# A change to a kernel

A Trainium2 kernel in Tile. Each change is traced through the code before it is run; then its result is given, and at the end why.

## The inputs

From the reference program:

~~~python
kernel_name = 'mk_conv_seq_d1_conv_nhwc256_79adce'
def setup_inputs(seed: int = 0):
    np.random.seed(seed)
    _w = jnp.asarray
    def _rec_inputs():
        import jax
        import jax.numpy as jnp
        _gk = jax.random.key(seed)
        x = -0.0002928 + 1 * jax.random.normal(jax.random.fold_in(_gk, 1), (4, 64, 64, 256), jnp.float32)
        return x
    x = _rec_inputs()
    def _L0_conv_setup():
        import jax, jax.numpy as jnp
        import numpy as np
        key = jax.random.key(seed)
        ks = jax.random.split(key, 8)
        B, W, H, C = (4, 64, 64, 256)
        C2 = C // 2
        s = 0.05
        x = jax.random.normal(ks[0], (B, W, H, C), dtype=jnp.float32)
        Wq = jax.random.normal(ks[1], (C, C2), dtype=jnp.float32) * s
        bq = jax.random.normal(ks[2], (C2,), dtype=jnp.float32) * s
        Wk = jax.random.normal(ks[3], (C, C2), dtype=jnp.float32) * s
        bk = jax.random.normal(ks[4], (C2,), dtype=jnp.float32) * s
        Wv = jax.random.normal(ks[5], (C, C), dtype=jnp.float32) * s
        bv = jax.random.normal(ks[6], (C,), dtype=jnp.float32) * s
        gamma = jnp.array([0.5], dtype=jnp.float32)
        return {'x': x, 'Wq': Wq, 'bq': bq, 'Wk': Wk, 'bk': bk, 'Wv': Wv, 'bv': bv, 'gamma': gamma}
    _L0_conv_all = _L0_conv_setup()
    _L0_conv_in = {k: v for k, v in _L0_conv_all.items() if k in ('Wq', 'bq', 'Wk', 'bk', 'Wv', 'bv', 'gamma', )}
    del _L0_conv_all
    return {
        "x": x,
        "L0_conv_Wq": _L0_conv_in["Wq"],
        "L0_conv_bq": _L0_conv_in["bq"],
        "L0_conv_Wk": _L0_conv_in["Wk"],
        "L0_conv_bk": _L0_conv_in["bk"],
        "L0_conv_Wv": _L0_conv_in["Wv"],
        "L0_conv_bv": _L0_conv_in["bv"],
        "L0_conv_gamma": _L0_conv_in["gamma"],
    }
~~~

## The kernel

This version passes the check below.

~~~python
from contextlib import ExitStack
from itertools import cycle
import concourse.bass as bass
import concourse.tile as tile
from concourse import mybir
from concourse.masks import make_identity
from concourse._compat import with_exitstack
F32 = mybir.dt.float32
F32R = mybir.dt.float32r
I32 = mybir.dt.int32
AF = mybir.ActivationFunctionType
ALU = mybir.AluOpType
AX = mybir.AxisListType
PSUM = bass.MemoryType.PSUM
DRAM = bass.MemoryType.DRAM
@with_exitstack
def kernel_body(
    ctx: ExitStack,
    tc: tile.TileContext,
    x: bass.AP,
    wq: bass.AP,
    bq: bass.AP,
    wk: bass.AP,
    bk: bass.AP,
    wv: bass.AP,
    bv: bass.AP,
    gamma: bass.AP,
    out: bass.AP,
):
    nc = tc.nc
    B, W, H, C = x.shape
    P = 128
    N = W * H
    C2 = C // 2
    NM = N // P
    KC = C // P
    NI = NM // 2
    Z_LOW, Z_HIGH = 2.0**-60, 2.0**80
    assert (C, C2, N, KC) == (256, P, 4096, 2)
    def columns(t, nb):
        return t.rearrange("b w h c -> b (w h c)").rearrange(
            "b (a s g f) -> b g a s f", a=P, s=2, f=nb
        )
    XB = 256
    xv = columns(x, XB)
    const = ctx.enter_context(tc.tile_pool(name="const", bufs=1))
    E = 2.0**-12
    UPPER = 1.0 - 2.0**-13
    REST = 1.0 / (1.0 + E)
    NB = 512
    NJ = NB // P
    NG = N // NB
    NU = NM // 2
    STEPS = NG * NU
    LOOK = 2
    xg, og = columns(x, NB), columns(out, NB)
    ident = const.tile([P, P], F32, name="ident")
    ones_r = const.tile([P, P], F32R, name="ones")
    ones = ones_r.bitcast(F32)
    again = const.tile([P, 1], I32, name="again")
    gam3 = const.tile([P, 3], F32, name="gam")
    gam, gam1, gam2 = (gam3[:, i : i + 1] for i in range(3))
    zs = const.tile([P, 1], F32, name="zs")
    rall = const.tile([P, B * NG, NJ], F32, name="rall")
    bias = const.tile([P, 2 * C2], F32, name="bias")
    bvs = const.tile([P, KC], F32, name="bvs")
    with ExitStack() as fast:
        fast.enter_context(tc.manual_schedule())
        pool = lambda name, bufs, **kw: fast.enter_context(
            tc.tile_pool(name=name, bufs=bufs, **kw)
        )
        qkv = pool("qkv", 1)
        ppool = pool("ppool", 2)
        work = pool("work", 2)
        kpool = pool("kpool", 3)
        dram = pool("dram", 2, space=DRAM)
        ps_e = pool("ps_e", 2, space=PSUM)
        ps_p = pool("ps_p", 1, space=PSUM)
        ps_o = pool("ps_o", 1, space=PSUM)
        vall = qkv.tile([P, NU, 2, 3, C], F32R, tag="v", name="v")
        wf = qkv.tile([P, 2, 3, KC, C], F32R, tag="wf", name="wf")
        zd = dram.tile([B * NG, P, NB], F32, tag="zd", name="zd", bufs=1)
        rd = dram.tile([B * NG, NB], F32, tag="rd", name="rd", bufs=1)
        xs4 = work.tile([P, 4, 2, XB], F32, tag="o", name="xs", bufs=1)
        raw = ppool.tile([P, 2, KC, C], F32, tag="x", name="raw")
        scaled = ppool.tile([P, 2, KC, C], F32, tag="x", name="scaled")
        nc.sync.dma_start(raw[:, 0, :, C2:], wk.rearrange("(k p) d -> p k d", p=P))
        nc.scalar.dma_start(raw[:, 0, :, :C2], wq.rearrange("(k p) d -> p k d", p=P))
        for s, engine in enumerate((nc.sync, nc.scalar)):
            engine.dma_start(xs4[:, 0, s], xv[0, 0][:, s])
        nc.sync.dma_start(raw[:, 1], wv.rearrange("(k p) e -> p k e", p=P))
        nc.gpsimd.memset(zs, 1.0)
        for eh in range(KC):
            nc.gpsimd.dma_start(bvs[:, eh : eh + 1], bv[eh * P : (eh + 1) * P].unsqueeze(1))
        rows = work.tile([P, XB], F32, tag="pf", name="rows")[:1]
        make_identity(nc, ident)
        nc.vector.tensor_scalar(ones_r, zs.to_broadcast([P, P]), 1.0, None, ALU.mult)
        nc.scalar.dma_start(rows[:, :C2], bq.unsqueeze(0))
        nc.scalar.dma_start(rows[:, C2:], bk.unsqueeze(0))
        nc.scalar.activation(zs, zs, AF.Exp)
        wp = ps_e.tile([P, P], F32, tag="e", name="wp")
        def warm(times):
            for _ in range(times):
                nc.tensor.matmul(wp, ones, ones, start=True, stop=True)
        warm(6)
        nc.gpsimd.dma_start(gam, gamma.partition_broadcast(P))
        qd, kf, vf, units, loads, now = {}, {}, {}, {}, {}, {}
        active, stores, xloads = [], [], []
        def proceed():
            for pieces in list(active):
                if next(pieces, StopIteration) is StopIteration:
                    active.remove(pieces)
        def split(h, l, d, y, two=False):
            nc.scalar.activation(h, y, AF.Identity, scale=UPPER * E)
            yield
            if two:
                nc.vector.scalar_tensor_tensor(
                    l, h.bitcast(F32), -1.0 / E, y, ALU.mult, ALU.add
                )
                nc.gpsimd.tensor_tensor(d, l.bitcast(F32), h.bitcast(F32), ALU.subtract)
                yield
                return
            for t, f in ((d, 1.0 / E + 1.0), (l, 1.0 / E)):
                nc.vector.scalar_tensor_tensor(t, h.bitcast(F32), -f, y, ALU.mult, ALU.add)
                yield
        def weights(w):
            y, c = scaled[:, w], E ** -(w + 1)
            engine = nc.gpsimd if w else nc.vector
            engine.tensor_scalar(y, raw[:, w], c, None, ALU.mult)
            h, l, d = (wf[:, w, f] for f in range(3))
            nc.scalar.activation(h, raw[:, w], AF.Identity, scale=UPPER * c)
            yield
            nc.vector.scalar_tensor_tensor(d, h.bitcast(F32), 1.0 + E, y, ALU.mult, ALU.subtract)
            yield
            nc.vector.tensor_tensor(l, y, h.bitcast(F32), ALU.subtract)
            yield
        def image(b):
            for g in range(NG):
                qd[b, g] = dram.tile([P, NJ, 3, P], F32, tag=f"qd{g}", name=f"qd_{b}_{g}")
            for t in range(NU):
                kf[b, t] = dram.tile([P, 2, 3, P], F32, tag=f"kf{t}", name=f"kf_{b}_{t}")
                vf[b, t] = dram.tile([P, 2, 3, C], F32, tag=f"vf{t}", name=f"vf_{b}_{t}")
        def bank(name, shape, b, ring):
            if b:
                tile_ = spare(name, shape)
                now["turn"] += 1
                return tile_
            pool, tag = next(rings[ring])
            return pool.tile(shape, F32, tag=tag, name=name)
        def spare(name, shape):
            pool, tag = now["banks"][now["turn"] % len(now["banks"])]
            return pool.tile(shape, F32, tag=tag, name=name)
        def x_pieces(t, b, i):
            pieces = xv[b, i].rearrange("(c j) s (k q i) -> q k j s c i", j=32, k=KC, q=4)
            for q in range(4):
                for k in range(KC):
                    to = t[q * 32 : (q + 1) * 32, k * XB : (k + 1) * XB]
                    yield to.rearrange("j (s c i) -> j s c i", s=2, c=4), pieces[q, k]
        BLOCKS = (8, 11, 14)
        def load_x(b, i):
            if b == B or i >= NI:
                return
            if b == 0:
                t = xs4[:, i % 4]
                if i in BLOCKS:
                    t = t.rearrange("p s f -> p (s f)")
                    for to, pieces in x_pieces(t, b, i):
                        nc.sync.dma_start(to, pieces)
                elif i:
                    nc.sync.dma_start(t, xv[b, i])
                loads["x", b, i] = t
                return
            pair = work.tile([P, 2, 2, XB], F32, tag="xd", name=f"x_{b}_{i}", bufs=1)
            for u in range(2):
                raw_x = pair[:, u].rearrange("p s f -> p (s f)")
                xloads.extend(x_pieces(raw_x, b, i + u))
                loads["x", b, i + u] = raw_x
        def transposed(b, i):
            xs = loads.pop(("x", b, i))
            tp = units["xt", b, i] = bank(f"xt_{b}_{i}", [P, KC, 2, P], b, 0)
            if b or i in BLOCKS:
                nc.vector.transpose(tp.rearrange("p k s a -> p (k s a)"), xs)
                return
            for k in range(KC):
                for s in range(2):
                    nc.tensor.transpose(tp[:, k, s, :], xs[:, s, k * P : (k + 1) * P], ident)
        def x_forms(b, i):
            y = units.pop(("xt", b, i))
            if b == 0:
                if i % 3 < 2:
                    f = ppool.tile([P, 3, KC, 2, P], F32R, tag="ld", name=f"xf_{b}_{i}")
                else:
                    f = work.tile([P, 4, KC, 2, P], F32R, tag="xf", name=f"xf_{b}_{i}", bufs=1)
                f = [f[:, j] for j in range(3)]
            else:
                if i % 2 == 0:
                    shape = [P, 2, KC, 2, 2, P]
                    f = work.tile(shape, F32R, tag="xf", name=f"xf_{b}_{i}", bufs=1)
                    d = work.tile([P, *shape[2:]], F32R, tag="xd", name=f"xd_{b}_{i}", bufs=1)
                    now["xf"] = [f[:, 0], f[:, 1], d]
                f = [y_[:, :, i % 2] for y_ in now["xf"]]
            units["xf", b, i] = f
            yield from split(*f, y, b == 0 and i > 1)
        def products(b, i, w, fs):
            xf = units["xf", b, i]
            if fs[0] == 2:
                ring = 1
                if b == 0 and w and i >= NI - 2:
                    ring = 0
                    next(rings[1])
                units[w, b, i] = bank(f"qv{w}_{b}_{i}", [P, 2, C], b, ring)
            to = units[w, b, i]
            for s in range(2):
                for f in fs:
                    for k in range(KC):
                        if w:
                            left, right = wf[:, 1, f, k, s * P : (s + 1) * P], xf[f][:, k]
                        else:
                            left, right = xf[f][:, k, s, :], wf[:, 0, f, k]
                        nc.tensor.matmul(
                            to[:, s, :],
                            left,
                            right.rearrange("p s a -> p (s a)") if w else right,
                            start=(f == 2 and s == k == 0),
                            stop=(f == 1 and k == KC - 1),
                            skip_group_check=True,
                        )
        def products_v(b, i, eh, fs):
            xf = now["xf"]
            if fs[0] == 2:
                units["v", b, i, eh] = bank(f"v{eh}_{b}_{i}", [P, 2, C], b, 1)
            to = units["v", b, i, eh]
            for f in fs:
                for k in range(KC):
                    nc.tensor.matmul(
                        to.rearrange("p u c -> p (u c)"),
                        wf[:, 1, f, k, eh * P : (eh + 1) * P],
                        xf[f][:, k].rearrange("p u s a -> p (u s a)"),
                        start=(f == 2 and k == 0),
                        stop=(f == 1 and k == KC - 1),
                        skip_group_check=True,
                    )
        def seed_qk(b, i):
            y = units[0, b, i]
            nc.vector.scalar_tensor_tensor(
                y, y, REST, bias.unsqueeze(1).to_broadcast([P, 2, C]), ALU.mult, ALU.add
            )
        def seed_v(i):
            y = units[1, 0, i]
            for eh in range(KC):
                nc.scalar.activation(
                    y[:, eh, :], y[:, eh, :], AF.Identity, bias=bvs[:, eh : eh + 1], scale=REST
                )
        def seed_v_pair(b, i, eh):
            y = units["v", b, i, eh]
            nc.scalar.activation(y, y, AF.Identity, bias=bvs[:, eh : eh + 1], scale=REST)
        def qk_forms(b, i):
            y = units.pop((0, b, i)).rearrange("p s (w a) -> p s w a", w=2)
            if b == 0 and i % 3 == 2:
                f = f3
            else:
                f = work.tile([P, 2, 2, 3, P], F32R, tag="pf", name=f"f_{b}_{i}")
            h = f[:, :, :, 0, :]
            nc.scalar.activation(h, y, AF.Identity, scale=UPPER / 64)
            yield
            for j, s, op in ((1, -64.0, ALU.add), (2, 64.0 * (1.0 + E), ALU.subtract)):
                nc.vector.scalar_tensor_tensor(
                    f[:, :, :, j, :], h.bitcast(F32), s, y, ALU.mult, op
                )
                yield
            for s in range(2):
                stores.append((kf[b, i // 2 + NU // 2 * s][:, i % 2], f[:, s, 1]))
                if b or s or i >= NJ:
                    stores.append((qd[b, i // NJ + NG // 2 * s][:, i % NJ], f[:, s, 0]))
                else:
                    stores.append((loads["q", 0, 0][:, i], f[:, s, 0]))
        def v_forms(i):
            y = units.pop((1, 0, i))
            units.pop(("xf", 0, i))
            yield from split(*(vall[:, i, :, f] for f in range(3)), y, i < NI - 2)
        def v_pair_forms(b, i, eh):
            y = units.pop(("v", b, i, eh))
            f = work.tile([P, 2, 3, C], F32R, tag="pf", name=f"vf{eh}_{b}_{i}")
            yield from split(*(f[:, :, j] for j in range(3)), y)
            for u in range(2):
                stores.append((vf[b, i + u][:, eh], f[:, u]))
        def store():
            for to, f in stores:
                if to.dtype == F32R:
                    nc.gpsimd.dma_start(to, f)
                else:
                    nc.sync.dma_start(to, f.bitcast(F32))
            stores.clear()
        def load_v(b, t, i):
            nc.gpsimd.dma_start(vall[:, t, i], vf[b, t][:, i])
        def q_tile(g, name, dtype=F32R):
            return work.tile([P, NJ, 3, P], dtype, tag=f"q{g % 2}", name=name, bufs=1)
        def load_q(b, g):
            loads["q", b, g] = q_tile(g, f"q_{b}_{g}")
            nc.gpsimd.dma_start(loads["q", b, g], qd[b, g])
        def load_k(n):
            b, u = divmod(n, STEPS)
            if b < B:
                t = kpool.tile([P, 2, 3, P], F32R, tag="k", name=f"k_{b}_{u}")
                nc.gpsimd.dma_start(t, kf[b, u % NU])
                loads["k", n] = t
        def forms(n, i, f):
            b, u = divmod(n, STEPS)
            return loads["k", n][:, i, f, :], loads["q", b, u // NU][:, :, f, :]
        def cross(n):
            if n >= B * STEPS:
                return
            for i in range(2):
                e = units["e", n, i] = ps_e.tile([P, NB], F32, tag="e", name=f"e_{n}_{i}")
                nc.tensor.matmul(e, *forms(n, i, 2), start=True, stop=False, skip_group_check=True)
                nc.scalar.mul(e, e, -REST)
        def energy(n):
            if n >= B * STEPS:
                return
            if n % NU:
                x = ppool.tile([P, 2, NB], F32, tag="x", name=f"x_{n}")
            else:
                x = ppool.tile([P, 2, NB], F32, tag="s", name=f"s_{n // NU}")
            units[n] = x
            for i in range(2):
                e = units.pop(("e", n, i))
                for f in range(2):
                    nc.tensor.matmul(
                        e, *forms(n, i, f), start=False, stop=(f == 1), skip_group_check=True
                    )
                nc.scalar.activation(x[:, i, :], e, AF.Exp, scale=(1.0 + E) ** 3 / E)
        def upper(n):
            if n >= B * STEPS:
                return
            h = ppool.tile([P, 2, NB], F32R, tag="h", name=f"h_{n}", bufs=3)
            nc.scalar.activation(h, units[n], AF.Identity, scale=UPPER)
            units[n] = units[n], h
        def halves(n):
            if n >= B * STEPS:
                return
            x, h = units[n]
            def summed():
                if n % NU:
                    s = now["s"]
                    nc.vector.tensor_tensor(s, s, x, ALU.add)
                else:
                    now["s"] = x
            def whole():
                s = now["sum"] = now["s"]
                nc.vector.tensor_tensor(s[:, 0, :], s[:, 0, :], s[:, 1, :], ALU.add)
            after = 0 < n < 5
            if not after:
                summed()
            if n % NU == NU - 1:
                whole()
            ld = ppool.tile([P, 2, 2, NB], F32R, tag="ld", name=f"ld_{n}")
            l, d = ld[:, 0], ld[:, 1]
            nc.vector.tensor_tensor(l, x, h.bitcast(F32), ALU.subtract)
            nc.vector.scalar_tensor_tensor(
                d, h.bitcast(F32), 1.0 + E, x, ALU.mult, ALU.subtract
            )
            if n == 2:
                next(vs)
                next(vs, None)
            if after:
                summed()
            units[n] = h, l, d
        def attend(n, j, order=(0, 1, 2)):
            t = n % NU
            if t == 0:
                for i, c in enumerate("ab"):
                    pool, tag = ps_o, f"{c}{j}"
                    if j and n >= (B - 1) * STEPS and n // NU % 2 == 0:
                        pool, tag = now["banks"][i]
                    now[c, j] = pool.tile([P, NB], F32, tag=tag, name=f"{c}{j}_{n // NU}")
            for f in order:
                to = now["ab"[f == 2], j]
                for i in (1, 0) if f == 1 else (0, 1):
                    nc.tensor.matmul(
                        to,
                        vall[:, t, i, f, j * P : (j + 1) * P],
                        units[n][f][:, i, :],
                        start=(t == 0 and i == 0 and f != 1),
                        stop=(t == NU - 1 and f != 0 and i == f // 2),
                        skip_group_check=True,
                    )
        def emptied(n, j, banks=None, only=None, vector=False):
            if j == 0:
                now["o"] = work.tile([P, 2, 2, NB], F32, tag="o", name=f"o_{n // NU}", bufs=1)
            for c, scale in enumerate((gam2, gam1)):
                if only in (None, c):
                    y = banks[c] if banks else now["ab"[c], j]
                    to = now["o"][:, c, j, :]
                    if vector:
                        nc.vector.tensor_scalar(to, y, scale, None, ALU.mult)
                    else:
                        nc.scalar.activation(to, y, AF.Identity, scale=scale)
        def finish(n, o, s):
            b, g = divmod(n, NG)
            r4 = rall[:, n, :]
            nc.sync.dma_start(zd[n], s[:, 0, :])
            yield
            y = q_tile(n, f"y_{n}", F32).rearrange("p j f a -> p (j f) a")
            for j in range(NJ):
                nc.sync.dma_start(
                    y[j * 32 : (j + 1) * 32, :NJ],
                    zd[n].rearrange("(a p) (j c) -> j p a c", p=32, j=NJ)[j],
                )
            for _ in range(3):
                yield
            nc.gpsimd.dma_start(o[:, 0], o[:, 1], accum_op=ALU.add)
            for _ in range(3):
                yield
            nc.vector.tensor_reduce(
                y[:, 4].rearrange("p (f c) -> p c f", f=NJ),
                y[:, :NJ].rearrange("p a (c f) -> p c f a", f=NJ),
                AX.X,
                ALU.add,
            )
            nc.vector.transpose(y[:, 5], y[:, 4])
            nc.vector.tensor_reduce(r4, y[:, 5].rearrange("p (f c) -> p f c", f=NJ), AX.X, ALU.add)
            nc.vector.reciprocal(r4, r4)
            nc.sync.dma_start(rd[n, :].rearrange("(p j) -> p j", j=NJ), r4)
            yield
            r = o[:, 1, 0]
            nc.sync.dma_start(r, rd[n, :].partition_broadcast(P))
            yield
            yield
            nc.vector.tensor_tensor(
                o[:, 0], o[:, 0], r.unsqueeze(1).to_broadcast([P, 2, NB]), ALU.mult
            )
            yield
            nc.gpsimd.dma_start(o[:, 0], xg[b, g], accum_op=ALU.add)
            for _ in range(3):
                yield
            nc.sync.dma_start(og[b, g], o[:, 0])
        def inside(ok, r):
            nc.vector.tensor_scalar(ok, r, 1.0 / Z_HIGH, None, ALU.is_ge)
            nc.vector.scalar_tensor_tensor(ok, r, 1.0 / Z_LOW, ok, ALU.is_le, ALU.mult)
        def finish_last(n, xr):
            b, g = B - 1, NG - 1
            S = now["sum"][:, 0, :]
            zp = ps_e.tile([P, NJ, 2], F32, tag="e", name="zp")
            for j in range(NJ):
                nc.tensor.matmul(
                    zp[:, j, :], S[:, j * P : (j + 1) * P], ones[:, :2], start=True, stop=True
                )
            attend(n, 0)
            r4 = rall[:, B * NG - 1, :]
            nc.vector.reciprocal(r4, zp[:, :, 0])
            o = work.tile([P, 2, NB], F32, tag="o", name="o_last", bufs=1)
            y0, y1 = o[:, 0, :], o[:, 1, :]
            nc.scalar.activation(y0, now["a", 0], AF.Identity, scale=gam2)
            ok = ppool.tile([P, 2, NB], F32, tag="x", name="last")[:, 0, : B * NG * NJ]
            inside(ok, rall.rearrange("p n j -> p (n j)"))
            nc.vector.tensor_reduce(zs, ok, AX.X, ALU.min)
            rp = ps_e.tile([P, NB], F32, tag="e", name="rp")
            for j in range(NJ):
                nc.tensor.matmul(
                    rp[:, j * P : (j + 1) * P],
                    r4[:, j : j + 1].to_broadcast([P, P]),
                    ident,
                    start=True,
                    stop=True,
                )
            np_ = ps_p.tile([P, 1], F32, tag="p0", name="np")
            nc.tensor.matmul(np_, ones, zs, start=True, stop=True)
            attend(n, 1, (2, 0, 1))
            nc.scalar.activation(y1, now["b", 1], AF.Identity, scale=gam1)
            nc.vector.scalar_tensor_tensor(y0, now["b", 0], gam1, y0, ALU.mult, ALU.add)
            nc.vector.tensor_scalar(again, np_, P - 0.5, None, ALU.is_lt)
            nc.vector.tensor_tensor(y0, y0, rp, ALU.mult)
            nc.vector.tensor_tensor(xr[:, 0, :], xr[:, 0, :], y0, ALU.add)
            nc.sync.dma_start(og[b, g][:, 0], xr[:, 0, :])
            nc.vector.scalar_tensor_tensor(y1, now["a", 1], gam2, y1, ALU.mult, ALU.add)
            nc.vector.tensor_tensor(y1, y1, rp, ALU.mult)
            nc.vector.tensor_tensor(xr[:, 1, :], xr[:, 1, :], y1, ALU.add)
            nc.sync.dma_start(og[b, g][:, 1], xr[:, 1, :])
        R = 2 * STEPS // NI
        def step(n, engine):
            if n < 0:
                return
            b, u = divmod(n, STEPS)
            i, r = divmod(u, R)
            b, i = b + 1, 2 * i
            if b >= B:
                return
            made = now["made"]
            def begin(key, pieces):
                made[key] = pieces
                next(pieces)
            if engine == "pe":
                if r == 5:
                    products(b, i, 0, (2,))
                    products(b, i + 1, 0, (2,))
                elif r == 6:
                    products(b, i, 0, (0, 1))
                    products(b, i + 1, 0, (0, 1))
                elif r in (9, 11):
                    products_v(b, i, r // 11, (2,))
                elif r in (10, 12):
                    products_v(b, i, r // 12, (0, 1))
            elif engine == "act":
                if r in (3, 4):
                    begin(("x", r - 3), x_forms(b, i + r - 3))
                elif r in (7, 8):
                    begin(("qk", r - 7), qk_forms(b, i + r - 7))
                elif r in (10, 12):
                    seed_v_pair(b, i, r // 12)
                    if r == 12:
                        load_x(b + (i + 2) // NI, (i + 2) % NI)
                elif r in (11, 13):
                    begin(("v", r // 13), v_pair_forms(b, i, r // 13))
            else:
                if r in (1, 2):
                    transposed(b, i + r - 1)
                elif r in (3, 4):
                    next(made["x", r - 3])
                    next(made["x", r - 3])
                elif r == 5:
                    seed_qk(b, i)
                    seed_qk(b, i + 1)
                elif 7 <= r <= 10:
                    next(made["qk", (r - 7) // 2])
                    if r % 2 == 0:
                        next(made["qk", (r - 7) // 2], None)
                elif 11 <= r <= 14:
                    next(made["v", (r - 11) // 2])
                    if r % 2 == 0:
                        next(made["v", (r - 11) // 2], None)
        now["made"] = {}
        now["turn"], now["banks"] = 0, [(ps_p, "p0"), (ps_p, "p1")]
        rings = cycle(now["banks"]), cycle([(ps_o, tag) for tag in ("a0", "b0", "a1", "b1")])
        image(0)
        loads["q", 0, 0] = q_tile(0, "q_0_0")
        f3 = q_tile(1, "f3").rearrange("p (s w) f a -> p s w f a", s=2)
        for i in range(4):
            load_x(0, i)
        transposed(0, 0)
        warm(2)
        w0, w1, x0 = weights(0), weights(1), x_forms(0, 0)
        for _ in range(3):
            next(w0)
        for _ in range(3):
            next(x0)
        bb = ps_e.tile([P, C], F32, tag="e", name="bb")
        nc.tensor.matmul(bb, ones[:1], rows, start=True, stop=True)
        nc.scalar.activation(bias, bb, AF.Identity, scale=REST)
        next(w1)
        nc.gpsimd.tensor_scalar(bvs, bvs, REST / E, None, ALU.mult)
        products(0, 0, 0, (2,))
        seed_qk(0, 0)
        transposed(0, 1)
        warm(1)
        load_x(0, 4)
        x1 = x_forms(0, 1)
        next(x1)
        next(w1)
        next(x1)
        next(w1)
        next(x1)
        nc.gpsimd.tensor_scalar(gam1, gam, 1.0 + E, None, ALU.mult)
        nc.gpsimd.tensor_scalar(gam2, gam1, 1.0 + E, None, ALU.mult)
        for i in range(NI):
            products(0, i, 0, (0, 1))
            qk = qk_forms(0, i)
            next(qk)
            if i == 0:
                products(0, 0, 1, (2,))
                seed_v(0)
                transposed(0, 2)
                load_x(0, 5)
                x2 = x_forms(0, 2)
                next(x2)
                next(x2)
            if i + 1 < NI:
                products(0, i + 1, 0, (2,))
                seed_qk(0, i + 1)
            next(qk)
            next(qk)
            next(qk, None)
            if i == NI - 1:
                next(vs)
                next(vs, None)
            products(0, i, 1, (0, 1))
            vs = v_forms(i)
            next(vs)
            if i < NI - 2:
                next(vs)
                next(vs, None)
            if i + 1 < NI:
                products(0, i + 1, 1, (2,))
                seed_v(i + 1)
            if i + 3 < NI:
                transposed(0, i + 3)
                for _ in x_forms(0, i + 3):
                    pass
            load_x(0, i + 6)
            store()
            if i in (7, 10):
                cross(i // 9)
            elif i in (8, 11):
                energy(i // 9)
            elif i in (9, 12):
                upper(i // 10)
            elif i == 14:
                halves(0)
            if i in (3, 6, 9):
                load_k(i // 3 - 1)
            elif i in (11, 13):
                load_k(i // 2 - 2)
        for n in range(B * STEPS):
            b, u = divmod(n, STEPS)
            g, t = divmod(u, NU)
            final = n == B * STEPS - 1
            if n == 0:
                image(1)
                load_x(1, 0)
            if u == STEPS - 5 and b + 2 < B:
                image(b + 2)
            if n == B * STEPS - 6:
                xr = ppool.tile([P, 2, NB], F32, tag="s", name="xr")
                nc.sync.dma_start(xr, xg[b, g])
            cross(n + LOOK)
            turn = t == NU - 1 and not final
            if t == 0 and n:
                upper(n + LOOK - 1)
            p = n - 2 + (n > 17)
            step(p, "act")
            late = n >= (B - 1) * STEPS
            if not final:
                attend(n, 0)
            if late and 1 <= t <= 2 and n > 1:
                emptied(n - 1 - t, 1, done, t - 1)
            energy(n + LOOK)
            load_k(n + LOOK + 3)
            store()
            if t == 0 and n:
                done = full
            if turn:
                emptied(n, 0)
            else:
                upper(n + LOOK)
            step(p, "pe")
            if turn:
                active.append(finish(n // NU, now["o"], now["s"]))
            if t == 0 and n and not late:
                emptied(n - 1, 1, done, vector=True)
            halves(n + 1)
            step(p, "dve")
            if final:
                finish_last(n, xr)
                break
            attend(n, 1)
            full = now["a", 1], now["b", 1]
            if n == 17:
                for engine in ("act", "pe", "dve"):
                    step(p + 1, engine)
            if t == 8 and n + NU < B * STEPS:
                load_q(*divmod(n // NU + 1, NG))
            for m in range(2 * NU):
                c, r = divmod(n + NU - 3 - 13 * m // 16, STEPS)
                if r == 0 and 0 < c < B:
                    load_v(c, m // 2, m % 2)
            proceed()
            for to, pieces in xloads[:6]:
                nc.sync.dma_start(to, pieces)
            del xloads[:6]
    NB = 512
    NG = N // NB
    NJ = NB // P
    NP = NM // 2
    with tc.If(nc.values_load(again[0:1, 0:1]) > 0), ExitStack() as general:
        pool = lambda name, bufs, **kw: general.enter_context(
            tc.tile_pool(name=name, bufs=bufs, **kw)
        )
        xpool, xtpool, qkv = pool("gx", 2), pool("gxt", 2), pool("gqkv", 1)
        ppool, work = pool("gp", NP + 2), pool("gw", 1)
        wqk_sb = qkv.tile([P, KC, 2 * C2], F32, tag="wqk", name="wqk_sb")
        nc.sync.dma_start(wqk_sb[:, :, :C2], wq.rearrange("(k p) d -> p k d", p=P))
        nc.sync.dma_start(wqk_sb[:, :, C2:], wk.rearrange("(k p) d -> p k d", p=P))
        wv_sb = qkv.tile([P, KC, C], F32, tag="wv", name="wv_sb")
        nc.sync.dma_start(wv_sb, wv.rearrange("(k p) e -> p k e", p=P))
        bqk_sb = qkv.tile([P, 2 * C2], F32, tag="bqk", name="bqk_sb")
        nc.gpsimd.dma_start(bqk_sb[:, :C2], bq.partition_broadcast(P))
        nc.gpsimd.dma_start(bqk_sb[:, C2:], bk.partition_broadcast(P))
        bv_sb = qkv.tile([P, KC], F32, tag="bv", name="bv_sb")
        for eh in range(KC):
            nc.gpsimd.dma_start(bv_sb[:, eh : eh + 1], bv[eh * P : (eh + 1) * P].unsqueeze(1))
        ps_s = pool("gs", 2, space=PSUM)
        ps_t = pool("gt", 2, space=PSUM)
        ps_o = pool("go", 1, space=PSUM)
        class Projection:
            def __init__(self, b, xpool, psum, xt_out, qk_out, v_out):
                self.b, self.xpool, self.psum = b, xpool, psum
                self.xt_out, self.qk_out, self.v_out = xt_out, qk_out, v_out
                self.xs, self.xt = {}, {}
            def load(self, g):
                if g < NI and g not in self.xs:
                    self.xs[g] = self.xpool.tile([P, 2, XB], F32, tag="x", name=f"x_{self.b}_{g}")
                    nc.sync.dma_start(self.xs[g], xv[self.b, g])
            def transposed(self, i):
                for g in range(i, i + 2):
                    self.load(g)
                pool, tag = self.psum()
                tp = pool.tile([P, KC, 2, P], F32, tag=tag, name=f"xt_{self.b}_{i}")
                for k in range(KC):
                    for s in range(2):
                        nc.tensor.transpose(
                            tp[:, k, s, :],
                            self.xs[i][:, s, k * P : (k + 1) * P],
                            ident,
                        )
                self.xt[i] = self.xt_out(i)
                nc.scalar.copy(self.xt[i], tp)
            def qk(self, i):
                pool, tag = self.psum()
                qk = pool.tile([P, 2, 2 * C2], F32, tag=tag, name=f"qk_{self.b}_{i}")
                for s in range(2):
                    for k in range(KC):
                        nc.tensor.matmul(
                            qk[:, s, :],
                            self.xt[i][:, k, s, :],
                            wqk_sb[:, k, :],
                            start=(k == 0),
                            stop=(k == KC - 1),
                        )
                for dst, o in self.qk_out(i):
                    w = dst.shape[2]
                    nc.vector.tensor_tensor(
                        dst,
                        qk[:, :, o : o + w],
                        bqk_sb[:, o : o + w].unsqueeze(1).to_broadcast([P, 2, w]),
                        ALU.add,
                    )
            def v(self, i):
                pool, tag = self.psum()
                vp = pool.tile([P, KC, C], F32, tag=tag, name=f"v_{self.b}_{i}")
                for eh in range(KC):
                    for k in range(KC):
                        nc.tensor.matmul(
                            vp[:, eh, :],
                            wv_sb[:, k, eh * P : (eh + 1) * P],
                            self.xt[i][:, k].rearrange("p s a -> p (s a)"),
                            start=(k == 0),
                            stop=(k == KC - 1),
                        )
                to, bias, scale = self.v_out(i)
                for eh in range(KC):
                    nc.scalar.activation(
                        to[:, eh, :],
                        vp[:, eh, :],
                        AF.Identity,
                        bias=bias[:, eh : eh + 1],
                        scale=scale,
                    )
        for b in range(B):
            pvT = qkv.tile([P, NM, C], F32, tag="pvT", name=f"gpvT_{b}")
            pq = qkv.tile([P, NM, P], F32, tag="pq", name=f"gpq_{b}")
            pk = qkv.tile([P, NM, P], F32, tag="pk", name=f"gpk_{b}")
            pqf = pq.rearrange("p j d -> p (j d)")
            pr = Projection(
                b,
                xpool,
                lambda: (ps_t, "t"),
                lambda i: xtpool.tile([P, KC, 2, P], F32, tag="xt", name=f"gxt_{b}_{i}"),
                lambda i: ((pq[:, i::NI, :], 0), (pk[:, i::NI, :], C2)),
                lambda i: (pvT[:, 2 * i : 2 * i + 2, :], bv_sb, 1.0),
            )
            for i in range(NI):
                pr.transposed(i)
                pr.qk(i)
                pr.v(i)
            for g in range(NG):
                ps = []
                mx = work.tile([P, 2, NB], F32, tag="mx", name=f"gmx_{b}_{g}")
                for t in range(NP):
                    sp = ps_s.tile([P, 2, NB], F32, tag="s", name=f"gs_{b}_{g}_{t}")
                    for h in range(2):
                        nc.tensor.matmul(
                            sp[:, h, :],
                            pk[:, 2 * t + h, :],
                            pqf[:, g * NB : (g + 1) * NB],
                            start=True,
                            stop=True,
                        )
                    p = ppool.tile([P, 2, NB], F32, tag="p", name=f"gp_{b}_{g}_{t}")
                    nc.scalar.copy(p, sp)
                    ps.append(p)
                    nc.vector.tensor_tensor(mx, mx if t else p, p, ALU.max)
                m1 = work.tile([P, NB], F32, tag="m1", name=f"gm1_{b}_{g}")
                nc.vector.tensor_tensor(m1, mx[:, 0, :], mx[:, 1, :], ALU.max)
                tp = ps_t.tile([P, NJ, P], F32, tag="t", name=f"gmt_{b}_{g}")
                for j in range(NJ):
                    nc.tensor.transpose(tp[:, j, :], m1[:, j * P : (j + 1) * P], ident)
                cm = work.tile([P, NJ], F32, tag="cm", name=f"gcm_{b}_{g}")
                nc.vector.tensor_reduce(cm, tp, AX.X, ALU.max)
                diag = work.tile([P, NJ, P], F32, tag="diag", name=f"gdiag_{b}_{g}")
                nc.vector.tensor_tensor(
                    diag,
                    ident.unsqueeze(1).to_broadcast([P, NJ, P]),
                    cm.unsqueeze(2).to_broadcast([P, NJ, P]),
                    ALU.mult,
                )
                sb = ps_t.tile([P, NB], F32, tag="t", name=f"gsb_{b}_{g}")
                nc.tensor.matmul(
                    sb, ones, diag.rearrange("p j n -> p (j n)"), start=True, stop=True
                )
                shift = work.tile([P, NB], F32, tag="shift", name=f"gshift_{b}_{g}")
                nc.vector.tensor_copy(shift, sb)
                ssum = work.tile([P, 2, NB], F32, tag="ssum", name=f"gssum_{b}_{g}")
                acc = [
                    ps_o.tile([P, NB], F32, tag=f"o{s}", name=f"go{s}_{b}_{g}")
                    for s in range(2)
                ]
                for t, p in enumerate(ps):
                    nc.vector.tensor_tensor(
                        p, p, shift.unsqueeze(1).to_broadcast([P, 2, NB]), ALU.subtract
                    )
                    nc.scalar.activation(p, p, AF.Exp)
                    if t == 0:
                        nc.vector.tensor_copy(ssum, p)
                    else:
                        nc.vector.tensor_tensor(ssum, ssum, p, ALU.add)
                    for h in range(2):
                        for s in range(2):
                            nc.tensor.matmul(
                                acc[s],
                                pvT[:, 2 * t + h, s * P : (s + 1) * P],
                                p[:, h, :],
                                start=(t == h == 0),
                                stop=(2 * t + h == NM - 1),
                            )
                xr = xpool.tile([P, 2, NB], F32, tag="xr", name=f"gxr_{b}_{g}")
                nc.sync.dma_start(xr, xg[b, g])
                nc.vector.tensor_tensor(ssum[:, 0, :], ssum[:, 0, :], ssum[:, 1, :], ALU.add)
                zb = ps_t.tile([P, NB], F32, tag="t", name=f"gzb_{b}_{g}")
                nc.tensor.matmul(zb, ones, ssum[:, 0, :], start=True, stop=True)
                r = work.tile([P, NB], F32, tag="r", name=f"gr_{b}_{g}")
                nc.vector.reciprocal(r, zb)
                for s in range(2):
                    y = work.tile([P, NB], F32, tag="y", name=f"gy_{b}_{g}_{s}")
                    nc.vector.scalar_tensor_tensor(y, r, gam, acc[s], ALU.mult, ALU.mult)
                    nc.vector.tensor_tensor(xr[:, s, :], xr[:, s, :], y, ALU.add)
                nc.sync.dma_start(og[b, g], xr)
_INS = [
    "x", "L0_conv_Wq", "L0_conv_bq", "L0_conv_Wk", "L0_conv_bk",
    "L0_conv_Wv", "L0_conv_bv", "L0_conv_gamma",
]
_OUT = (4, 64, 64, 256)
def kernel(**inputs):
    import numpy as _np
    import concourse.bacc as _bacc
    from concourse.bass_utils import run_bass_kernel_spmd as _run
    nc = _bacc.Bacc("TRN2", target_bir_lowering=False, num_devices=1)
    arrays, args = {}, []
    for name in _INS:
        a = _np.ascontiguousarray(inputs[name])
        arrays[f"in_{name}_dram"] = a
        args.append(
            nc.dram_tensor(
                f"in_{name}_dram", a.shape, mybir.dt.from_np(a.dtype), kind="ExternalInput"
            ).ap()
        )
    args.append(nc.dram_tensor("out_0_dram", _OUT, F32, kind="ExternalOutput").ap())
    with tile.TileContext(nc) as tc:
        kernel_body(tc, *args)
    r = _run(nc, [arrays], core_ids=[0])
    return r.results[0]["out_0_dram"]
~~~

## The check

Each version is built for the chip and then run in the instruction-level simulator with its race detector on. The run must end, and the outputs must be finite and agree with the reference within bounds. A version can fail by a data race, a semaphore race, a deadlock, NaN or inf, wrong values, a read of memory that it has not written, or a refusal by the build. The simulator fills memory that was never written with NaN and refuses most reads of bytes that still belong to an earlier tile. Tile gives a tile its slot at its first write; tiles of one tag take their slots in the order in which the code first writes them, while other ready work may be reordered; a deadlock over slots is found when the kernel is built.

## Change 1, to the kernel above

~~~diff
--- before.py
+++ after.py
@@ -103,9 +103,10 @@
             for _ in range(times):
                 nc.tensor.matmul(wp, ones, ones, start=True, stop=True)
         warm(6)
+        nc.tensor.matmul(wp[:, :64], ones, ones[:, :64], start=True, stop=True)
         nc.gpsimd.dma_start(gam, gamma.partition_broadcast(P))
         qd, kf, vf, units, loads, now = {}, {}, {}, {}, {}, {}
-        active, stores, xloads = [], [], []
+        active, stores, xloads, later = [], [], [], []
         def proceed():
             for pieces in list(active):
                 if next(pieces, StopIteration) is StopIteration:
@@ -156,16 +157,18 @@
                 for k in range(KC):
                     to = t[q * 32 : (q + 1) * 32, k * XB : (k + 1) * XB]
                     yield to.rearrange("j (s c i) -> j s c i", s=2, c=4), pieces[q, k]
-        BLOCKS = (8, 11, 14)
+        def issue(pieces):
+            for to, piece in xloads[:pieces]:
+                nc.sync.dma_start(to, piece)
+            del xloads[:pieces]
+        BLOCKS = (12, 15)
         def load_x(b, i):
             if b == B or i >= NI:
                 return
             if b == 0:
                 t = xs4[:, i % 4]
                 if i in BLOCKS:
-                    t = t.rearrange("p s f -> p (s f)")
-                    for to, pieces in x_pieces(t, b, i):
-                        nc.sync.dma_start(to, pieces)
+                    t = apart[:, BLOCKS.index(i)]
                 elif i:
                     nc.sync.dma_start(t, xv[b, i])
                 loads["x", b, i] = t
@@ -277,7 +280,7 @@
         def v_forms(i):
             y = units.pop((1, 0, i))
             units.pop(("xf", 0, i))
-            yield from split(*(vall[:, i, :, f] for f in range(3)), y, i < NI - 2)
+            yield from split(*(vall[:, i, :, f] for f in range(3)), y, True)
         def v_pair_forms(b, i, eh):
             y = units.pop(("v", b, i, eh))
             f = work.tile([P, 2, 3, C], F32R, tag="pf", name=f"vf{eh}_{b}_{i}")
@@ -359,9 +362,9 @@
             nc.vector.scalar_tensor_tensor(
                 d, h.bitcast(F32), 1.0 + E, x, ALU.mult, ALU.subtract
             )
-            if n == 2:
-                next(vs)
-                next(vs, None)
+            if n in (1, 2):
+                next(later[n - 1])
+                next(later[n - 1], None)
             if after:
                 summed()
             units[n] = h, l, d
@@ -536,6 +539,9 @@
         f3 = q_tile(1, "f3").rearrange("p (s w) f a -> p s w f a", s=2)
         for i in range(4):
             load_x(0, i)
+        apart = work.tile([P, 2, 2 * XB], F32, tag="xd", name="apart", bufs=1)
+        for u, i in enumerate(BLOCKS):
+            xloads.extend(x_pieces(apart[:, u], 0, i))
         transposed(0, 0)
         warm(2)
         w0, w1, x0 = weights(0), weights(1), x_forms(0, 0)
@@ -553,6 +559,7 @@
         transposed(0, 1)
         warm(1)
         load_x(0, 4)
+        issue(2)
         x1 = x_forms(0, 1)
         next(x1)
         next(w1)
@@ -570,32 +577,36 @@
                 seed_v(0)
                 transposed(0, 2)
                 load_x(0, 5)
+                issue(2)
                 x2 = x_forms(0, 2)
                 next(x2)
                 next(x2)
             if i + 1 < NI:
                 products(0, i + 1, 0, (2,))
+                if i + 3 in BLOCKS:
+                    transposed(0, i + 3)
                 seed_qk(0, i + 1)
             next(qk)
             next(qk)
             next(qk, None)
-            if i == NI - 1:
-                next(vs)
-                next(vs, None)
             products(0, i, 1, (0, 1))
             vs = v_forms(i)
             next(vs)
             if i < NI - 2:
                 next(vs)
                 next(vs, None)
+            else:
+                later.append(vs)
             if i + 1 < NI:
                 products(0, i + 1, 1, (2,))
                 seed_v(i + 1)
             if i + 3 < NI:
-                transposed(0, i + 3)
+                if i + 3 not in BLOCKS:
+                    transposed(0, i + 3)
                 for _ in x_forms(0, i + 3):
                     pass
             load_x(0, i + 6)
+            issue({0: 4, 9: 2, 10: 2}.get(i, i < 5))
             store()
             if i in (7, 10):
                 cross(i // 9)
@@ -625,7 +636,7 @@
             turn = t == NU - 1 and not final
             if t == 0 and n:
                 upper(n + LOOK - 1)
-            p = n - 2 + (n > 17)
+            p = n - 3 + 2 * (n > 17)
             step(p, "act")
             late = n >= (B - 1) * STEPS
             if not final:
@@ -656,6 +667,7 @@
             if n == 17:
                 for engine in ("act", "pe", "dve"):
                     step(p + 1, engine)
+                    step(p + 2, engine)
             if t == 8 and n + NU < B * STEPS:
                 load_q(*divmod(n // NU + 1, NG))
             for m in range(2 * NU):
@@ -663,9 +675,7 @@
                 if r == 0 and 0 < c < B:
                     load_v(c, m // 2, m % 2)
             proceed()
-            for to, pieces in xloads[:6]:
-                nc.sync.dma_start(to, pieces)
-            del xloads[:6]
+            issue(6)
     NB = 512
     NG = N // NB
     NJ = NB // P
~~~

### Trace

1. The hunks, in order.
 - `nc.tensor.matmul(wp[:, :64], ones, ones[:, :64], ...)`: one more warm-up matmul into half of `wp` (ps_e tag "e").
 - `later = []`: a new list.
 - `issue(pieces)`: sends the first entries of `xloads` on the sync queue. `BLOCKS` becomes (12, 15), and `load_x` hands those units `apart[:, 0]` or `apart[:, 1]` instead of a quarter of `xs4`.
 - `v_forms`: `two` is always True, which concerns units 14 and 15.
 - `halves`: the tail of the v forms runs at n = 1 and n = 2, from `later`.
 - `apart`: [P, 2, 512] F32, work tag "xd", bufs=1. Sixteen pieces are queued.
 - `issue(2)` twice, then `issue({0: 4, 9: 2, 10: 2}.get(i, i < 5))`.
 - `transposed(0, i + 3)` moves earlier for the two block units. The tail of `vs` at i = 15 goes away, and `later.append(vs)` takes its place for i = 14 and 15.
 - `p = n - 3 + 2 * (n > 17)`, and an extra `step(p + 2, engine)` at n = 17.
 - `issue(6)` replaces the inline loop.

2. Extra warm matmul. Stationary is [128,128], moving [128,64], output [128,64], inside the [128,128] tile and inside one bank. It has `start=True`, the instructions just before it on PE are the matmuls of `warm(6)` into the same tile, and nothing reads `wp`. `ones_r` is written before it by `nc.vector.tensor_scalar(ones_r, ...)`. Legal and harmless.

3. Are all bytes of `apart` written before they are read? `x_pieces` yields 4 × 2 = 8 pieces per unit, each 32 partitions by 256 columns, which tile [128, 512] exactly. Unit 12 has list entries 0–7 and unit 15 entries 8–15.
 - Issued: 2 after `load_x(0, 4)`, 2 in i = 0 after `load_x(0, 5)`, 4 at the end of i = 0, total 8.
 - Trips 1, 2, 3, 4 have `get(i, True)`; a bool slices as 1, so 12 in total.
 - Trips 5–8 issue `False`, which is 0. Trips 9 and 10 issue 2 each: 16.
 - The read of unit 12 is at i = 9 (i + 3 = 12), with 8 issued; the read of unit 15 is at i = 12, with 16 issued. Both are complete in program order, so each transpose has its DMA writers before it as dependencies.

4. Names. `loads["x", 0, 12]` is set by `load_x(0, 6 + 6)` at i = 6 and popped at i = 9; 15 is set at i = 9 and popped at i = 12. `apart` is bound before the first trip that uses it, since the earlier calls `load_x(0, 0..5)` never take the block branch. The operand shape [P, 512] matches `tp.rearrange("p k s a -> p (k s a)")`, 2·2·128 = 512.

5. Slot "xd". `apart` is 1024 × 4 = 4096 bytes per partition, the same as `pair` [2,2,256] and `xd` forms [2,2,2,128]; there is no growth. Does a later tile find the single slot busy for ever? First writes come in the order `apart` (DMA in the prologue), then `x_1_0` at the `issue(6)` that ends n = 0. The last read of `apart` is `transposed(0, 15)` at i = 12, long before. The list is empty by i = 10, so the pieces that `load_x(1, 0)` adds at n = 0 are alone in it.

6. `xs4` reuse. Units 8, 11 and 14 now load straight with `nc.sync.dma_start(t, xv[b, i])` and take the PE transpose with the [P, 2, 256] view, as other units do. Unit 8 loads at i = 2 into quarter 0, whose last reader `transposed(0, 4)` was at i = 1. Unit 14 loads at i = 8 into quarter 2, read by unit 10 at i = 7. Every writer follows its reader in code order.

7. PSUM ring 0 with the moved transposes. The order among the x tiles is still 0..15, so unit 12 takes p0 and unit 15 takes p1. The previous holder of p0, xt_0_10, was consumed in `x_forms(0, 10)` at i = 7; that of p1, xt_0_13, at i = 10. The sixteen turns leave the cycle at p0, so `products(0, 14, 1)` takes p0 at i = 13 and unit 15 takes p1 at i = 14, after xt_0_14 (i = 11) and xt_0_15 (i = 12) were read. The moved transpose is DVE between PE products and `seed_qk`, on a different bank from both.

8. Deferred v tails: can p0 or p1 be wanted before they are read? `later` is [vs14, vs15]. `halves(1)` runs at n = 0 and `halves(2)` at n = 1, so p0 is last read at n = 0 and p1 at n = 1. Next claimant: `transposed(1, 0)` at p = 1, now n = 4, and `transposed(1, 1)` at n = 5. The loop at i = 15 claims nothing more from ring 0, and attend at n = 0 takes a0, b0, a1, b1. Nothing needs the banks before the tails are issued, so no slot cycle.

9. Generator trips. With `two` True, the first `next` writes h, the second writes l on DVE and d on GpSimd, and the third returns, absorbed by `next(..., None)`. So both forms are written by two calls. The value: l = y − h/E and d = l − h = y − h(1/E + 1), the same d as the other branch gives. GpSimd reads only `vall` in SBUF; the Trainium skill's PSUM page says GpSimd cannot touch PSUM, and y is read only by ACT and DVE. The first read of `vall[:, 14]` in `attend` comes at n = 14, after the writes at n = 0.

10. Does the shift of `p` lose or repeat a step? n = 0..17 gives p = −3..14, then 15 and 16 at n = 17, then n = 18 gives 17. Every p occurs once. Steps 15 and 16 have r = 15 and r = 0, for which none of the three engines has a branch.

11. The shifted first pair. `load_x(1, 2)` is at r = 12, now n = 15. Its slot "xd" is still held by `xd_1_0`, last read by `products_v` at r = 12 in the PE part of n = 15. The first DMA of the new pair is at the end of n = 15, after it. Pieces go 6, 6, 4 at n = 15, 16, 17, and `transposed(1, 2)` is at p = 17, n = 18: all 16 precede it. On the single slot this margin is the thinnest in the change, yet it holds.
 The last v form finishes at p = 14 in n = 17 (p1), before `transposed(1, 3)` takes p1 at n = 19; p0 was released at p = 12. Tag "pf": vf1 is first written at n = 16, and f_1_1 was stored at n = 14.
 `load_x(1, 0)` pieces end at n = 2, before n = 4.

12. Weighing. No place leaves a read before its write, a slot whose release comes after the wait for it, or a changed value beyond rounding. The riskiest new access is the DVE transpose of `apart[:, 1]` at i = 12, closed by `issue({0: 4, 9: 2, 10: 2}.get(i, i < 5))`, whose sum with the earlier calls is exactly 16 by i = 10. The forecast is that the check will pass.

Verdict before the run: it passes the check (chance of passing: 88 in 100).

### Result

The version passed the check. It also gave the right result on a Trainium2 chip.

## Why change 1 passed

A near version read memory that it had not written, or went out of bounds:

~~~text
RuntimeError: Attempt to read data for sbuf tensor apart_169 (id: 22) accessed memory that's partially uninitialized
~~~

From that version to this one:

~~~diff
--- before.py
+++ after.py
@@ -560,4 +560,5 @@
         warm(1)
         load_x(0, 4)
+        issue(2)
         x1 = x_forms(0, 1)
         next(x1)
~~~

The version holds because every piece of `apart` is issued before the block transpose that reads it. The list holds 16 entries, 8 for unit 12 and then 8 for unit 15. `issue(2)` after `load_x(0, 4)`, `issue(2)` after `load_x(0, 5)` and the end-of-trip calls send 2 + 2 + 4 by the end of i = 0, one each at i = 1 to 4, and 2 each at i = 9 and 10: 16. `transposed(0, 12)` at i = 9 follows 12 of them, and `transposed(0, 15)` at i = 12 follows all 16.

The near version lacks only the first `issue(2)`. Unit 12 still finds its 8 pieces, since 10 are out by i = 9, but only 14 are out at i = 12. The loop over q is outside the loop over k, so the missing two are q = 3 with both k: partitions 96 to 127 of `apart[:, 1]`. They would go out only at the `issue(6)` of n = 0. The message names `apart_169` as partially uninitialized but not the reading instruction; likely it is the transpose of unit 15.

The deciding rule is the stated check: a version can fail by a read of memory that it has not written, as the message confirms. Tile orders a read after the writes that the code has already traced; it cannot add a DMA that the code issues later.

The trace in hindsight. The forecast was right, and step 3 decided it by counting the issued pieces against the reading trips; step 12 named the same line as the riskiest.

Step 3 has one false number: "with 8 issued". By the read of unit 12 at i = 9, 2 + 2 + 4 + 4 = 12 pieces have been issued. The conclusion stands, because unit 12 needs the first 8. Step 11 also names a wrong last reader: `products_v` at r = 12 is called with `(0, 1)` and reads only the forms in tag "xf", so `xd_1_0`, which is form 2, is last read at r = 11 in the PE part of n = 14. The slot is therefore free one trip earlier than step 11 says, and its conclusion stands.

The pass in the simulator and the right result on a chip agree with steps 8 and 11 on the deferred v tails and the single "xd" slot. The near version's chip behaviour was not run.

To carry over. When a load is cut into pieces that are issued a few at a time across an unrolled loop, add up the issued counts, with a bool slice bound counted as 0 or 1, and compare the sum with the piece count before the trip that reads each buffer.
